# A change to a kernel

A Trainium2 kernel in raw Bass. Each change is traced through the code before it is run; then its result is given, and at the end why.

## The inputs

From the reference program:

~~~python
kernel_name = 'mk_metaformer_d4_conv_nchw256_r4_7619d2'
~~~

The reference program's inputs, by name, type and shape:

~~~text
x: float32 [16, 64, 24, 24]
L0_conv_w1: float32 [8, 64]
L0_conv_b1: float32 [8]
L0_conv_w2: float32 [64, 8]
L0_conv_b2: float32 [64]
L0_ffn_gate_w: float32 [64, 8]
L0_ffn_gate_b: float32 [8]
L0_ffn_W1: float32 [8, 64, 128]
L0_ffn_b1: float32 [8, 128]
L0_ffn_W2: float32 [8, 128, 64]
L0_ffn_b2: float32 [8, 64]
L1_conv_w1: float32 [8, 64]
L1_conv_b1: float32 [8]
L1_conv_w2: float32 [2, 128, 8]
L1_conv_b2: float32 [2, 128]
L1_ffn_Wr: float32 [64, 8]
L1_ffn_br: float32 [8]
L1_ffn_ln_g: float32 [8, 64]
L1_ffn_ln_b: float32 [8, 64]
L1_ffn_W1: float32 [8, 64, 256]
L1_ffn_b1: float32 [8, 256]
L1_ffn_W2: float32 [8, 256, 64]
L1_ffn_b2: float32 [8, 64]
L2_conv_w1: float32 [32, 64]
L2_conv_w2: float32 [64, 32]
L2_conv_w_enc: float32 [1, 64]
L2_conv_b_enc: float32 [1]
L2_ffn_router_w: float32 [8, 64]
L2_ffn_w1: float32 [8, 682, 64]
L2_ffn_w2: float32 [8, 64, 682]
L2_ffn_w3: float32 [8, 682, 64]
L3_conv_weight: float32 [64, 1, 3, 3]
L3_conv_bias: float32 [64]
L3_ffn_router_w: float32 [8, 64]
L3_ffn_w1: float32 [8, 682, 64]
L3_ffn_w2: float32 [8, 64, 682]
L3_ffn_w3: float32 [8, 682, 64]
~~~

## The kernel

This version passes the check below. Parts that the changes do not touch are left out, as marked.

~~~python
import numpy as np
import concourse.bass as bass
from concourse import mybir
from contextlib import ExitStack
FP32 = mybir.dt.float32
FP16 = mybir.dt.float16
I32 = mybir.dt.int32
ALU = mybir.AluOpType
ACT = mybir.ActivationFunctionType
AX = mybir.AxisListType
ds = bass.ds
B, C, HW = 16, 64, 24
PIX = HW * HW
P = 128
HALVES = 2
HB = B // HALVES
QS = HB // 2
NTOK = HB * PIX
NT = NTOK // P
QT = NT // 2
E, TOPK = 8, 2
ROWS = 256
SUB = ROWS // P
UNROLL = 4
JOIN = 1
TILES = -(-((TOPK * NTOK + E * (ROWS - 1)) // ROWS) // UNROLL) * UNROLL
WORD = 7
MAXE = -(-NTOK // ROWS)
AHEAD = 3
WSCALE = 16.0
RW = 2 * C + 2
H0, H1, H2 = 128, 256, 682
CH = 114
NCH = 6
HP = NCH * CH
SPLIT = 2
NSP, NFU = 2 * SPLIT, NCH - 2 * SPLIT
TBANK = 4
# ... lines 39 to 48 stand in the diff
def constants():
    k = np.zeros((P, KCOLS), np.float32)
    p = np.arange(P)
    def put(name, a):
        k[:, _K[name][0]:_K[name][0] + _K[name][1]] = np.asarray(a, np.float32).reshape(-1, _K[name][1])
    put("ident", np.eye(P))
    put("tri", p[:, None] < p[None, :])
    put("blk", (p[:, None] // C) == (p[None, :] // C))
    put("i2", (p[:, None] % C) == np.arange(C)[None, :])
    tok = np.arange(QT)[None, :] * P + p[:, None]
    s, pix = tok // PIX, tok % PIX
    r, c = (pix // HW) % 2, pix % 2
    sr, sc = 2 * r - 1, 2 * c - 1
    sign = np.stack([np.ones_like(r), sc, sr, sr * sc], -1)
    own = s[:, :, None] == np.arange(QS)
# ... lines 64 to 69 stand in the diff
    put("thr", (np.arange(MAXE) * ROWS)[None])
    return k
_S = {}
_at = 0
for _n, _w in (("c0w1", 16), ("c0w2", P), ("c0b1", 1), ("c0b2", 1), ("c1w1", 16), ("c1w2", 4 * P), ("c1b1", 1),
               ("c1b2", 4), ("c2w1", C), ("c2w2", P), ("c2we", 1), ("c2be", 1), ("c3w", 9), ("c3b", 1),
# ... lines 76 to 79 left out
def token_major(x):
    a = x.reshape(HALVES, 2, QS, C, PIX).transpose(0, 2, 4, 1, 3).reshape(HALVES, QT, P, 2 * C)
    return np.ascontiguousarray(a.transpose(0, 2, 1, 3).reshape(HALVES, P, NT * C))
def image_major(t):
    a = t.reshape(HALVES, P, QT, 2, C).transpose(0, 2, 1, 3, 4).reshape(HALVES, QS, PIX, 2, C)
    return np.ascontiguousarray(a.transpose(0, 3, 1, 4, 2).reshape(B, C, HW, HW))
def small_table(w):
    t = np.zeros((P, SCOLS), np.float32)
    def put(name, rows, cols, a):
        at = _S[name][0]
        t[rows, at + cols.start:at + cols.stop] = a
    for q in range(2):
        cq, hq, zq = slice(q * C, (q + 1) * C), slice(q * 8, (q + 1) * 8), slice(q * 32, (q + 1) * 32)
        one = slice(0, 1)
        put("c0w1", cq, hq, w["L0_conv_w1"].T)
        put("c0w2", hq, cq, w["L0_conv_w2"].T)
# ... lines 96 to 118 left out
def bias_table(w):
# ... lines 120 to 122 left out
    return np.ascontiguousarray(np.concatenate(b1 + ln + b2, 1))
def narrow_experts(w, l):
    up = np.concatenate([w[f"L{l}_ffn_W1"].transpose(1, 0, 2).reshape(C, -1)] * 2, 0)
    w2 = w[f"L{l}_ffn_W2"].reshape(E, -1, P, C).transpose(2, 0, 1, 3).reshape(P, -1)
    return np.ascontiguousarray(np.concatenate([up, w2], 1))
def wide_experts(w, l):
    pad = HP - H2
    ups = []
    for n in ("w1", "w3"):
        u = np.pad(w[f"L{l}_ffn_{n}"], ((0, 0), (0, pad), (0, 0))).transpose(2, 0, 1).reshape(C, E * HP)
        ups.append(np.concatenate([u, u], 0))
    d = np.pad(w[f"L{l}_ffn_w2"], ((0, 0), (0, 0), (0, pad))).transpose(2, 0, 1).reshape(NCH, CH, E, C)
    split = d[:NSP].transpose(1, 2, 0, 3).reshape(CH, E * NSP * C)
    plain = d[NSP:].transpose(1, 2, 0, 3).reshape(CH, E * NFU * C)
    return (np.ascontiguousarray(np.concatenate(ups, 1)),
            np.ascontiguousarray(np.concatenate([split, plain], 1)))
class Turn:
    def __init__(self):
        self.n = {}
    def __call__(self, sem, by=1):
        self.n[id(sem)] = self.n.get(id(sem), 0) + by
        return self.n[id(sem)]
def program(nc, I, out):
    ctx = ExitStack()
    with ctx:
        def sb(name, shape, dt=FP32):
# ... lines 149 to 156 stand in the diff
        xn = sb("xn", [P, NT, C])
        tmp = sb("tmp", [P, NT, C])
        rowsb = [sb(f"rowsb{h}", [P, NT, RW], FP16) for h in range(HALVES)]
        w01 = sb("w01", [P, 2 * E * (H0 + H1)], FP16)
        wA = {0: w01[:, 0:E * H0], 1: w01[:, 2 * E * H0:2 * E * H0 + E * H1]}
        wB = {0: w01[:, E * H0:2 * E * H0], 1: w01[:, 2 * E * H0 + E * H1:]}
# ... lines 163 to 177 left out
        st = sb("st", [P, 8, NT])
        lg, eq, k1, k2 = (sb(n, [P, NT, E]) for n in ("lg", "eq", "k1", "k2"))
        ex = sb("ex", [P, NT * E + NT])
        mt = sb("mt", [P, E * NT], FP16)
        incl = sb("incl", [P, E, NT])
        r8 = sb("r8", [P, 6, E])
        spare = tmp[:, :, :].rearrange("p t c -> p (t c)")
        cmp_ = spare[:, 0:E * MAXE]
        NEID = TILES + WORD - UNROLL
        eidf = spare[0:1, E * MAXE:(MAXE + NEID) * E]
        eidr = spare[0:1, (MAXE + NEID) * E:(MAXE + NEID) * E + NEID]
        eidw = spare[0:1, (MAXE + NEID) * E + NEID:(MAXE + NEID) * E + NEID + TILES // UNROLL]
# ... lines 190 to 207 stand in the diff
        hl = [sb(f"hl{i}", [P, 4 * ROWS], FP16) for i in range(SPLIT)]
        hid = hb
        NARROW = {0: E * (H0 + C), 1: E * (H1 + 2 * C)}
# ... lines 211 to 217 stand in the diff
        PB = [ctx.enter_context(nc.psum_tensor(f"bank{i}", [P, 512], FP32)) for i in range(8)]
        def kc(name, rows=P):
            return K[0:rows, _K[name][0]:_K[name][0] + _K[name][1]]
        def sc(name, p0=0, p1=P):
            return S[p0:p1, _S[name][0]:_S[name][0] + _S[name][1]]
        ident = kc("ident")
        PARTS = [(0, 4 * TBANK), (4 * TBANK, NT)]
        NP = len(PARTS)
        names = ("const_ld small_ld rows_zero x_ld0 x_ld1 dve_chain consts_done centred squared "
# ... lines 227 to 244 stand in the diff
            return l * HALVES + h
        def group_base(l, h):
            return sum(G[a] * TILES for a, b in order[:n_of(l, h)])
        def tile_base(l, h):
            return n_of(l, h) * TILES
        LOOPS = TILES // UNROLL
        assert (LOOPS - 2) % JOIN == 0
        def experts(eng, h, i, tiles=range(-1, WORD - 1)):
            w = eng.value_load(eid[h][0:1, ds(i, 1)], min_val=0, max_val=E ** WORD - 1)
            return {k: eng.snap((w >> (3 * (k + 1))) & (E - 1), min_val=0, max_val=E - 1) for k in tiles}
        def middle(eng, body):
            with eng.Fori(0, (LOOPS - 2) // JOIN) as i:
                for j in range(JOIN):
                    body(i * JOIN + (j + 1))
        def split_base(l, h):
            return (n_of(l, h) - n_of(2, 0)) * TILES * SPLIT
        def hold(k, g):
            return prod[g if g < SPLIT else SPLIT + k % 2]
        def wait_from(eng, semaphore, value):
            if not isinstance(value, int) or value > 0:
                eng.wait_ge(semaphore, value)
        def pieces(q, s4):
            m = s4 // 2
            if s4 % 2 == 0:
                return [xn[:, 2 * (9 * m + t) + q, :] for t in range(4)] + [mx[:, 0, 2 * m + q, :]]
            return [mx[:, 1, 2 * m + q, :]] + [xn[:, 2 * (9 * m + 5 + t) + q, :] for t in range(4)]
        def pair(t, j):
# ... lines 272 to 278 stand in the diff
            t0 = 9 * m + (0, 4, 5)[k]
            return t0, t0 + (4, 1, 4)[k]
        NV = 6
        GAIN_BANKS = [(6, 7), (0, 1), (2, 3), (4, 5)]
        @block.sync
        def _(sp):
            turn = Turn()
            sp.dma_start(x[0][:, :, :].rearrange("p t c -> p (t c)"), I["tokens"][0]).then_inc(s["x_ld0"], 16)
            sp.dma_start(K[:, :], I["konst"]).then_inc(s["const_ld"], 16)
            sp.dma_start(S[:, :], I["small"]).then_inc(s["small_ld"], 16)
            sp.dma_start(x[1][:, :, :].rearrange("p t c -> p (t c)"), I["tokens"][1]).then_inc(s["x_ld1"], 16)
            sp.dma_start(bias[:, :], I["bias"]).then_inc(s["bias_ld"], 16)
            for l in (0, 1):
                sp.dma_start(stage[l][:, 0:NARROW[l]], I[f"narrow{l}"]).then_inc(s[f"stage_ld{l}"], 16)
            def load_stage(l, pieces):
                for k in pieces:
                    if l == 2 and k < 2:
                        sp.wait_ge(s["stage_used"], k + 1)
                    else:
                        sp.wait_ge(s["w_lo"], (l - 2) * PIECES + max(k - 1, 0))
                    if k < 4:
                        dst, src = stage[k % 2][:, 0:UPW], I[f"up{l}"][:, k * UPW:(k + 1) * UPW]
                    else:
                        dst, src = stage[k % 2][0:CH, 0:E * NCH * C], I[f"down{l}"]
                    sp.dma_start(dst, src).then_inc(s[f"stage_ld{k % 2}"], 16)
            load_stage(2, range(2))
            def moe(l, h):
                n, tb = n_of(l, h), tile_base(l, h)
                ahead = AHEAD if l < 2 else 2
# ... lines 308 to 339 stand in the diff
                for h in range(HALVES):
                    moe(l, h)
# ... lines 342 to 396 stand in the diff
            def ln():
                for t0, t1 in PARTS:
                    a.wait_ge(s["centred"], turn(s["centred"]))
                    a.activation(tmp[:, t0:t1, :], xn[:, t0:t1, :], ACT.Square).then_inc(s["squared"], 1)
                a.wait_ge(s["var_ready"], turn(s["var_ready"]))
# ... lines 402 to 413 left out
            def conv(l):
# ... lines 415 to 418 left out
                elif l == 1:
# ... lines 420 to 430 left out
            def prep(l, h):
# ... lines 432 to 436 left out
                for p, (t0, t1) in enumerate(PARTS):
                    a.wait_ge(s["xn_ready"], 2 * NP * n_of(l, h) + NP + p + 1)
                    a.activation(rowsb[h][:, t0:t1, 0:C], xn[:, t0:t1, :], ACT.Copy).then_inc(s["split_hi"], 1)
                a.wait_ge(s["logit_shift"], turn(s["logit_shift"]))
                a.activation(ex[:, :], ex[:, :], ACT.Exp).then_inc(s["exp_ready"], 1)
            def wprep(l):
                if l == 3:
                    a.wait_ge(s["y_done"], tile_base(3, 0))
                for k in range(PIECES):
                    a.wait_ge(s[f"stage_ld{k % 2}"], 16 * turn(s[f"stage_ld{k % 2}"]))
                    if k < 4:
                        dst = (gA, uA)[k // 2][:, k % 2 * UPW:(k % 2 + 1) * UPW]
                        src = stage[k % 2][:, 0:UPW]
                    else:
                        dst = dV[:, :, 0, :]
                        src = stage[0][0:CH, 0:E * NSP * C].rearrange("p (k c) -> p k c", c=C)
                    a.activation(dst, src, ACT.Copy, scale=WSCALE).then_inc(s["w_hi"], 1)
            def moe01(l, h):
                gb = group_base(l, h)
                chunks = l + 1
                def body(i):
                    es = experts(a, h, i, range(UNROLL))
                    for k in range(UNROLL):
                        v = i * UNROLL + (gb + k)
                        a.wait_ge(s["h_ps"], v + 1)
                        wait_from(a, s["hp_ready"], v - 1)
                        wait_from(a, s["y_grp"], v - 3)
                        for c in range(chunks):
                            o = slice(c * ROWS, (c + 1) * ROWS)
                            b1 = b1T[l][:, ds(es[k] * chunks + c, 1)]
                            for dst in (hid[k % 2], hid_hl[k]):
                                ins = a.activation(dst[:, o], PB[k][:, o], ACT.Gelu, scale=1.0 / WSCALE, bias=b1)
                        ins.then_inc(s["gelu_ready"], 1)
                body(0)
                middle(a, body)
                body(LOOPS - 1)
            def moe23(l, h):
                gb, tb = group_base(l, h), tile_base(l, h)
                g0, sb_ = group_base(2, 0), split_base(l, h)
                def silu(i, k, g):
                    q = k * G[l] + g
                    w = i * (UNROLL * G[l]) + (gb + q)
                    a.wait_ge(s["h_ps"], w + 1)
                    if g < SPLIT:
                        a.wait_ge(s["hp_ready"], i * (UNROLL * SPLIT) + (g0 + sb_ + (k - 1) * SPLIT + g + 1))
                    else:
                        a.wait_ge(s["y_grp"], w + 1 - 2 * G[l])
                    a.activation(hold(k, g)[0:CH, :], PB[q % 2][0:CH, :], ACT.Silu, scale=1.0 / WSCALE
                                 ).then_inc(s["s_ready"], 1)
                def high(i, k, g):
                    w = i * (UNROLL * G[l]) + (gb + k * G[l] + g)
                    a.wait_ge(s["prod_ready"], w + 1 - g0)
                    a.wait_ge(s["y_grp"], w + 1 - G[l])
                    a.activation(hl[g][0:CH, 0:2 * ROWS], hold(k, g)[0:CH, :], ACT.Copy).then_inc(s["hi_ready"], 1)
# ... lines 491 to 499 stand in the diff
                    for k in range(UNROLL):
                        for g in range(G[l]):
                            silu(i, k, g)
                            if g > 0:
                                high(i, k, g - 1)
                            if g == 1 and not (last and k + 2 >= UNROLL):
                                take(i, k, 2)
                take(0, 0, 0)
                take(0, 1, 0)
                body(0)
                middle(a, body)
                body(LOOPS - 1, last=True)
            def first_weights():
                for l in (0, 1):
                    if l == 0:
                        a.wait_ge(s["stage_ld0"], 16 * turn(s["stage_ld0"]))
                    else:
                        a.wait_ge(s["w01_done"], 1)
                        turn(s["stage_ld1"])
                    a.activation(wA[l][:, :], up_in[l], ACT.Copy, scale=WSCALE)
                    a.activation(wD[l][:, :].rearrange("p (k s c) -> p k s c", s=2, c=C)[:, :, 0, :],
                                 w2_in[l].rearrange("p (k c) -> p k c", c=C), ACT.Copy, scale=WSCALE).then_inc(s["w_hi"], 1)
            for l in range(NL):
                for h in range(HALVES):
# ... lines 524 to 528 left out
                for h in range(HALVES):
# ... lines 530 to 533 left out
        def _(v):
            turn = Turn()
            def link(ins):
                ins.then_inc(s["dve_chain"], 1)
                v.wait_ge(s["dve_chain"], turn(s["dve_chain"]))
            def bc(ap, m):
# ... lines 540 to 551 stand in the diff
                                    ).then_inc(s["centred"], 1)
                for t0, t1 in PARTS:
                    v.wait_ge(s["squared"], turn(s["squared"]))
                    ins = v.tensor_reduce(st[:, 0, t0:t1], tmp[:, t0:t1, :], AX.X, ALU.add)
                link(ins)
# ... lines 557 to 563 left out
                for t0, t1 in PARTS:
                    v.tensor_tensor(xn[:, t0:t1, :], xn[:, t0:t1, :], bc(st[:, 4, t0:t1], C), ALU.mult
                                    ).then_inc(s["xn_ready"], 1)
                v.wait_ge(s["xn_ready"], turn(s["xn_ready"], NP))
            def gained(dst, src, kind, op):
                for k in range(NV):
                    if k % 3 == 0:
                        v.wait_ge(s["gain_ps"], turn(s["gain_ps"]))
                    t0, t1 = gain_view(k)
                    g = PB[GAIN_BANKS[kind][k // 3]][:, (k % 3) * P:(k % 3 + 1) * P]
                    g = g.unsqueeze(1).broadcast_to([P, t1 - t0, P])
                    d = dst[:, 2 * t0:2 * t1, :].rearrange("p (t q) c -> p t (q c)", q=2)
                    r = src[:, 2 * t0:2 * t1, :].rearrange("p (t q) c -> p t (q c)", q=2)
                    ins = v.tensor_tensor(d, r, g, op)
                link(ins)
            def apply_gate(xh):
                v.wait_ge(s["gate_ready"], turn(s["gate_ready"]))
                v.tensor_copy(gx[:, 0:QS * C].rearrange("p (k c) -> p k c", c=C), bc(gate[:, :], C)).then_inc(s["gate_wide"], 1)
                gained(tmp, xn, 0, ALU.mult)
                v.tensor_tensor(xh[:, :, :], xh[:, :, :], tmp[:, :, :], ALU.add).then_inc(s["applied"], 1)
                v.wait_ge(s["applied"], turn(s["applied"]))
            def conv0(xh, h):
# ... lines 586 to 592 left out
                v.tensor_scalar(srow[:, 1, :], srow[:, 0, :], -1.0 / PIX, None, ALU.mult).then_inc(s["rows_ready"], 1)
# ... lines 594 to 623 left out
            def conv1(xh, h):
# ... lines 625 to 630 left out
                v.tensor_copy(gx[:, :].rearrange("p (k c) -> p k c", c=C),
                              bc(par[:, :, :].rearrange("p k s -> p (k s)"), C)).then_inc(s["par_ready"], 1)
# ... lines 633 to 637 left out
                v.tensor_tensor(xh[:, :, :], xh[:, :, :], tmp[:, :, :], ALU.add).then_inc(s["applied"], 1)
# ... lines 639 to 648 left out
                link(v.tensor_tensor(sk(36), sk(36), bt(kc("k4"), QS), ALU.mult))
# ... lines 650 to 665 left out
            def conv3(xh, h):
                flat = tmp[:, :, :].rearrange("p t c -> p (t c)")
# ... lines 668 to 695 left out
                link(v.tensor_tensor(eq[:, :, :], eq[:, :, :], bt(kc("e8"), NT), ALU.mult))
                link(v.tensor_reduce(st[:, 7, :], eq[:, :, :], AX.X, ALU.max))
                link(v.tensor_tensor(mask[:, :, :], eq[:, :, :], bc(st[:, 7, :], E), ALU.is_equal))
            def route(l, h):
                flat = tmp[:, :, :].rearrange("p t c -> p (t c)")
                tr_out(flat)
                t_count(len(TB))
                v.wait_ge(s["split_hi"], turn(s["split_hi"], NP))
                v.tensor_tensor(rowsb[h][:, :, C:2 * C], xn[:, :, :], rowsb[h][:, :, 0:C], ALU.subtract)
                v.wait_ge(s["logits_ps"], turn(s["logits_ps"]))
                src = PB[5][:, 0:QT * 16].rearrange("p (t e) -> p t e", e=E)
                if l < 2:
                    link(v.tensor_tensor(lg[:, :, :], src, bt(sc(f"rb{l}"), NT), ALU.add))
                else:
                    link(v.tensor_copy(lg[:, :, :], src))
# ... lines 711 to 713 left out
                exv = ex[:, 0:NT * E].rearrange("p (t e) -> p t e", e=E)
                link(v.tensor_tensor(exv, lg[:, :, :], bc(m1, E), ALU.subtract))
                link(v.scalar_tensor_tensor(lg[:, :, :], k1[:, :, :], -BIG, lg[:, :, :], ALU.mult, ALU.add))
                link(v.tensor_reduce(m2, lg[:, :, :], AX.X, ALU.max))
                v.tensor_tensor(ex[:, NT * E:], m2, m1, ALU.subtract).then_inc(s["logit_shift"], 1)
                top(lg[:, :, :], k2, m2)
                v.tensor_tensor(mt[:, :].rearrange("p (e t) -> p t e", e=E), k1[:, :, :], k2[:, :, :], ALU.add
                                ).then_inc(s["onehot_ready"], 1)
                v.wait_ge(s["exp_ready"], turn(s["exp_ready"]))
                link(v.tensor_reduce(st[:, 2, :], exv, AX.X, ALU.add))
                link(v.reciprocal(gts[h][:, 0, :], st[:, 2, :]))
                link(v.tensor_tensor(gts[h][:, 1, :], gts[h][:, 0, :], ex[:, NT * E:], ALU.mult))
                if l > 0:
                    link(v.tensor_tensor(st[:, 2, :], gts[h][:, 0, :], gts[h][:, 1, :], ALU.add))
                    if l > 1:
# ... lines 729 to 735 stand in the diff
                one = onef[:, 0:1]
                inf = incl[:, :, :].rearrange("p e t -> p (e t)")
                link(v.tensor_tensor_scan(inf, one.broadcast_to([P, E * NT]), PB[7][:, 0:E * NT], 0.0, ALU.mult, ALU.add))
                link(v.tensor_tensor(incl[:, :, :], incl[:, :, :], cnt, ALU.subtract))
                link(v.tensor_tensor(incl[:, :, :], incl[:, :, :], rank, ALU.add))
                link(v.tensor_reduce(r8[:, 0, :], cnt, AX.X, ALU.add))
                cv = cmp_.rearrange("p (e k) -> p e k", e=E)
                link(v.tensor_tensor(cv, bc(r8[:, 0, :], MAXE), bt(kc("thr"), E), ALU.is_gt))
# ... lines 744 to 748 left out
                link(v.scalar_tensor_tensor(r8[:, 5, :], r8[:, 4, :], float(ROWS), r8[:, 5, :], ALU.mult, ALU.add))
                link(v.tensor_tensor(incl[:, :, :], incl[:, :, :], bc(r8[:, 5, :], NT), ALU.add))
                pv = incl[:, :, :].rearrange("p e t -> p t e")
                for k, m in enumerate((k1, k2)):
                    link(v.tensor_tensor(eq[:, :, :], m[:, :, :], pv, ALU.mult))
                    link(v.tensor_reduce(st[:, 2, :], eq[:, :, :], AX.X, ALU.add))
                    ins = v.tensor_copy(pos[h][:, k, :], st[:, 2, :])
                    if k == 0:
                        link(ins)
                ins.then_inc(s["pos_ready"], 1)
                v.wait_ge(s["pos_ready"], n_of(l, h) + 1)
                ev = eidf.rearrange("p (t e) -> p t e", e=E)
                link(v.tensor_tensor(ev, bt(r8[0:1, 2, :], NEID), bc(kc("tile", 1), E), ALU.is_le))
                link(v.tensor_reduce(eidr, ev, AX.X, ALU.add))
                link(v.tensor_scalar(eidr, eidr, float(E - 1), None, ALU.min))
                link(v.tensor_copy(eidw, eidr[:, WORD - 1::UNROLL]))
                for k in reversed(range(WORD - 1)):
                    link(v.scalar_tensor_tensor(eidw, eidw, float(E), eidr[:, k:k + TILES - UNROLL + 1:UNROLL], ALU.mult, ALU.add))
                v.tensor_copy(eid[h][:, :], eidw).then_inc(s["route_ready"], 1)
# ... lines 768 to 775 stand in the diff
                for k in range(PIECES):
                    v.wait_ge(s["w_hi"], turn(s["w_hi"]))
                    if k < 4:
                        hi, lo = ((gA, gB), (uA, uB))[k // 2]
                        at = slice(k % 2 * UPW, (k % 2 + 1) * UPW)
                        v.scalar_tensor_tensor(lo[:, at], stage[k % 2][:, 0:UPW], WSCALE, hi[:, at], ALU.mult, ALU.subtract
                                               ).then_inc(s["w_lo"], 1)
                    else:
                        src = stage[0][0:CH, 0:E * NSP * C].rearrange("p (k c) -> p k c", c=C)
                        v.scalar_tensor_tensor(dV[:, :, 1, :], src, WSCALE, dV[:, :, 0, :], ALU.mult, ALU.subtract)
                        v.tensor_scalar(dF[:, :], stage[0][0:CH, E * NSP * C:E * NCH * C], WSCALE, None, ALU.mult
                                        ).then_inc(s["w_lo"], 1)
            def moe(l, h):
                n, tb, gb = n_of(l, h), tile_base(l, h), group_base(l, h)
# ... lines 790 to 815 stand in the diff
                    w = (l + 1) * ROWS
                    p = hid_hl[k]
                    v.tensor_tensor(p[:, 2 * ROWS:2 * ROWS + w], hid[k % 2][:, 0:w], p[:, 0:w], ALU.subtract
                                    ).then_inc(s["hp_ready"], 1)
                def body01(i, last=False, first=False):
                    es = experts(v, h, i, range(0 if first else -1, UNROLL if last else UNROLL - 1))
                    for k in range(UNROLL):
                        split(i, k)
                        if k > 0:
                            evict(i, k - 1, es[k - 1])
                        elif not first:
                            evict(i - 1, UNROLL - 1, es[-1])
                        if not (last and k + AHEAD >= UNROLL):
                            take(i, k, AHEAD)
                    if last:
                        evict(i, UNROLL - 1, es[UNROLL - 1])
                g0, sb_ = group_base(2, 0), split_base(l, h)
                def product(i, k, g):
                    q = k * G[l] + g
                    p = hold(k, g)[0:CH, :]
                    v.wait_ge(s["s_ready"], i * (UNROLL * G[l]) + (gb + q + 1 - g0))
                    v.tensor_tensor(p, PB[2 + q % 2][0:CH, :], p, ALU.mult).then_inc(s["prod_ready"], 1)
                def low(i, k, g):
                    v.wait_ge(s["hi_ready"], i * (UNROLL * SPLIT) + (sb_ + k * SPLIT + g + 1))
                    v.tensor_tensor(hl[g][0:CH, 2 * ROWS:4 * ROWS], hold(k, g)[0:CH, :], hl[g][0:CH, 0:2 * ROWS], ALU.subtract
                                    ).then_inc(s["hp_ready"], 1)
# ... lines 842 to 863 left out
            def first_weights():
                v.wait_ge(s["l1b_ps"], 1)
# ... lines 866 to 869 left out
                ins.then_inc(s["w01_done"], 1)
                for l in (0, 1):
                    v.wait_ge(s["w_hi"], turn(s["w_hi"]))
                    v.scalar_tensor_tensor(wB[l][:, :], up_in[l], WSCALE, wA[l][:, :], ALU.mult, ALU.subtract)
                    wv = wD[l][:, :].rearrange("p (k s c) -> p k s c", s=2, c=C)
                    v.scalar_tensor_tensor(wv[:, :, 1, :], w2_in[l].rearrange("p (k c) -> p k c", c=C), WSCALE, wv[:, :, 0, :],
                                           ALU.mult, ALU.subtract).then_inc(s["stage_used"], 1)
                    v.tensor_scalar(b2R[l], b2R[l], WSCALE, None, ALU.mult)
                v.wait_ge(s["small_ld"], 16)
                v.tensor_scalar(wencb[:, :], kc("blk"), sc("c2we"), None, ALU.mult).then_inc(s["b_done"], 1)
            v.wait_ge(s["const_ld"], 16)
            v.tensor_copy(id16[:, :], ident)
            v.tensor_copy(tri16[:, :], kc("tri"))
            v.memset(one16[:, :], 1.0)
            v.tensor_scalar(i15[:, :], kc("i2"), 1.5, None, ALU.mult).then_inc(s["consts_done"], 1)
            v.wait_ge(s["rows_zero"], 2)
            v.wait_ge(s["consts_done"], 1)
            for l in range(NL):
                for h in range(HALVES):
                    prep(l, h)
                    if l == 0 and h == 0:
                        first_weights()
                if l == 3:
                    wprep()
                for h in range(HALVES):
# ... lines 895 to 900 stand in the diff
            def wait_part(n, norm, j):
                for p, (t0, _) in enumerate(PARTS):
                    if 2 * j == t0:
                        pe.wait_ge(s["xn_ready"], NP * (2 * n + norm) + p + 1)
            def transposes(src, sem_ps, n=None, norm=0):
                for b, (j0, j1) in enumerate(TB):
                    if n is not None:
                        wait_part(n, norm, j0)
                    for j in range(j0, j1):
                        ins = pe.transpose(PB[b][:, (j - j0) * P:(j - j0 + 1) * P], src(j), ident)
                    ins.then_inc(sem_ps, 1)
            def conv0(n):
                pe.wait_ge(s["mixed_ready"], turn(s["mixed_ready"]))
                for smp in range(HB):
                    ops = pieces(*divmod(smp, QS))
                    for i, o in enumerate(ops):
                        ins = pe.matmul(PB[0][0:1, smp * C:(smp + 1) * C], onef[:, 0:1], o, start=(i == 0), stop=(i == 4))
                ins.then_inc(s["sums_ps"], 1)
                for smp in range(HB):
                    q, s4 = divmod(smp, QS)
                    ops = pieces(q, s4)
                    for i, o in enumerate(ops):
# ... lines 923 to 931 left out
                pe.matmul(PB[2][:, 0:QS], kc("blk"), sm[:, 0:4], start=True, stop=True).then_inc(s["tr_ps"], 1)
# ... lines 933 to 997 left out
            def conv3(n):
# ... lines 999 to 1001 left out
                flat = tmp[:, :, :].rearrange("p t c -> p (t c)")
                transposes(lambda j: flat[:, j * P:(j + 1) * P], s["res_ps"])
            def route(l, h):
                pe.wait_ge(s["applied"], n_of(l, h) + 1)
                transposes(lambda j: pair(xn, j), s["t_ps"], n_of(l, h), 1)
                flat = tmp[:, :, :].rearrange("p t c -> p (t c)")
# ... lines 1008 to 1012 left out
                ins.then_inc(s["logits_ps"], 1)
                pe.wait_ge(s["onehot_ready"], turn(s["onehot_ready"]))
                pe.matmul(PB[6][:, 0:E * NT], tri16[:, :], mt[:, :], start=True, stop=True)
                pe.matmul(PB[7][:, 0:E * NT], one16[:, :], mt[:, :], start=True, stop=True).then_inc(s["rank_ps"], 1)
            def prep(l, h):
                n = n_of(l, h)
                if n > 0:
                    pe.wait_ge(s["route_ready"], n)
                if l == 0:
                    pe.wait_ge(s["xn_ready"], NP * (2 * n + 1))
                (conv0, conv1, conv2, conv3)[l](n)
                route(l, h)
            def moe(l, h):
                n, tb, gb = n_of(l, h), tile_base(l, h), group_base(l, h)
# ... lines 1027 to 1029 left out
                def turn_rows(i, k, t):
                    r = (k + t) % UNROLL
                    pe.wait_ge(xs_ld[r], i * 16 + 16 * (LOOPS * n + 1 + (k + t) // UNROLL))
                    if t == 0 or (l >= 2 and isinstance(i, int)):
                        wait_from(pe, s["xT_done"], i * UNROLL + (tb + k + t - 1))
# ... lines 1035 to 1037 left out
                    ins.then_inc(s["xT_ps"], 1)
                def up01(i, k, t, e):
                    r = (k + t) % UNROLL
                    pe.wait_ge(s["xT_done"], i * UNROLL + (tb + k + t + 1))
# ... lines 1042 to 1046 left out
                    ins.then_inc(s["h_ps"], 1)
                def down01(i, k, e):
                    pe.wait_ge(s["hp_ready"], i * UNROLL + (gb + k + 1))
# ... lines 1050 to 1059 left out
                    ins.then_inc(s["y_grp"], 1)
# ... lines 1061 to 1068 left out
                def up23(i, k, g, e):
                    q = k * g_ + g
                    if g == 0:
                        pe.wait_ge(s["xT_done"], i * UNROLL + (tb + k + 1))
# ... lines 1073 to 1079 left out
                    ins.then_inc(s["h_ps"], 1)
                def down23(i, k, g, e):
                    if g < SPLIT:
                        pe.wait_ge(s["hp_ready"], i * (UNROLL * SPLIT) + (g0 + split_base(l, h) + k * SPLIT + g + 1))
# ... lines 1084 to 1102 left out
                    ins.then_inc(s["y_grp"], 1)
# ... lines 1104 to 1117 left out
                pe.wait_ge(s["route_ready"], 2 * (l + 1))
# ... lines 1119 to 1133 left out
            def first_weights():
                pe.wait_ge(s["route_ready"], 1)
                pe.wait_ge(s["bias_ld"], 16)
# ... lines 1137 to 1142 left out
                ins.then_inc(s["l1b_ps"], 1)
# ... lines 1144 to 1172 left out
~~~

## The check

Each version is built for the chip and then run in the instruction-level simulator with its race detector on. The run must end, and the outputs must be finite and agree with the reference within bounds. A version can fail by a data race, a semaphore race, a deadlock, NaN or inf, wrong values, a read of memory that it has not written, or a refusal by the build. The simulator fills memory that was never written with NaN and refuses most reads of bytes that still belong to an earlier tile.

## Change 1, to the kernel above

~~~diff
--- before.py
+++ after.py
@@ -39,10 +39,11 @@
 TB = [(b * TBANK, min(QT, (b + 1) * TBANK)) for b in range(-(-QT // TBANK))]
 EPS_C, EPS_T = 1e-6, 1e-5
 BIG = 1e30
+FAR = 33632256.0
 _K = {}
 _at = 0
 for _n, _w in (("ident", P), ("tri", P), ("blk", P), ("i2", C), ("haar", QT * QS * 4), ("ind", QT * QS),
-               ("mask", 2), ("e8", E), ("k4", 4), ("tile", TILES + WORD - UNROLL), ("thr", MAXE)):
+               ("mask", 2), ("e8", E), ("k4", 4), ("dest", TOPK * NT), ("tile", TILES + WORD - UNROLL), ("thr", MAXE)):
     _K[_n] = (_at, _w)
     _at += _w
 KCOLS = _at
@@ -64,6 +65,8 @@
     put("haar", own[:, :, :, None] * sign[:, :, None, :])
     put("ind", own)
     put("mask", np.stack([p < P // 2, p >= P // 2], -1))
+    dest = p[:, None] * NT + np.arange(NT)[None]
+    put("dest", np.concatenate([dest + k * NTOK for k in range(TOPK)], 1))
     put("e8", (E - np.arange(E))[None])
     put("k4", (4 - np.arange(4))[None])
     put("tile", np.arange(TILES + WORD - UNROLL)[None] - 1)
@@ -149,8 +152,9 @@
             return ctx.enter_context(nc.sbuf_tensor(name, shape, dt))
         def sem(name):
             return ctx.enter_context(nc.semaphore(name))
-        rows_d = [nc.dram_tensor(f"rows_{h}", [TILES * ROWS, RW // 2], I32).ap() for h in range(HALVES)]
-        y_d = [nc.dram_tensor(f"y_{h}", [TILES * ROWS, C], FP32).ap() for h in range(HALVES)]
+        NL = 4
+        rows_d = [[nc.dram_tensor(f"rows_{l}_{h}", [TILES * ROWS, RW // 2], I32).ap() for h in range(HALVES)] for l in range(NL)]
+        y_d = [nc.dram_tensor(f"y_{h}", [TOPK * NTOK, C], FP32).ap() for h in range(HALVES)]
         K = sb("K", [P, KCOLS])
         S = sb("S", [P, SCOLS])
         x = [sb(f"x{h}", [P, NT, C]) for h in range(HALVES)]
@@ -190,18 +194,19 @@
         eid = [sb(f"eid{h}", [1, TILES // UNROLL], I32) for h in range(HALVES)]
         pos = [sb(f"pos{h}", [P, TOPK, NT], I32) for h in range(HALVES)]
         gts = [sb(f"gts{h}", [P, TOPK, NT]) for h in range(HALVES)]
-        mx = sb("mx", [P, 2, 4, C])
-        srow = sb("srow", [1, 2, HB * C])
+        mx = tmp[:, 0:8, :].rearrange("p (k t) c -> p k t c", k=2)
         nsW = sb("nsW", [P, QS, C])
         sm = sb("sm", [P, 64])
         mid = sb("mid", [P, QS])
         gate = sb("gate", [P, QS])
         par = sb("par", [P, 4, QS])
         gx = sb("gx", [P, 4 * QS * C])
+        srow = gx[0:1, :].rearrange("p (k c) -> p k c", k=2)
         nsA, nsY, nsZ = (gx[:, k * QS * C:(k + 1) * QS * C].rearrange("p (s c) -> p s c", c=C) for k in (1, 2, 3))
         xs = [sb(f"xs{i}", [P, SUB * RW], FP16) for i in range(UNROLL)]
         xT = [sb(f"xT{i}", [P, ROWS], FP16) for i in range(UNROLL)]
-        gt = [sb(f"gt{i}", [P, SUB]) for i in range(UNROLL)]
+        ids = [sb(f"ids{h}", [P, TILES * SUB], I32) for h in range(HALVES)]
+        land = sb("land", [P, NT, C])
         act = [sb(f"act{i}", [P, 2 * ROWS]) for i in range(2)]
         hb = [sb(f"hb{i}", [P, 2 * ROWS]) for i in range(2)]
         prod = act + hb
@@ -211,7 +216,6 @@
         up_in = {0: stage[0][:, 0:E * H0], 1: stage[1][:, 0:E * H1]}
         w2_in = {0: stage[0][:, E * H0:NARROW[0]], 1: stage[1][:, E * H1:NARROW[1]]}
         hid_hl = [t[:, :] for t in hl] + [t[:, :].bitcast(FP16) for t in act]
-        yb = [sb(f"yb{i}", [P, SUB * C]) for i in range(2)]
         ysb = [sb(f"ysb{i}", [P, SUB * C]) for i in range(UNROLL)]
         PW = HW + 2
         pad = w01[:, 0:2 * QS * PW * PW].bitcast(FP32).rearrange("p (s a b) -> p s a b", s=QS, a=PW)
@@ -227,18 +231,20 @@
                  "var_ready std_ready xn_ready mixed_ready sums_ps rows_ready cov_ps diag_ready tr_ps normv_ready "
                  "norm_root ns_ready ns_ps col_ps v_ready hid_ps hid_ready gate_ps gate_ready gain_ps applied "
                  "pool_ps out4_ps out4_ready gate_wide par_ready band_ps band_ready z_ps z_ready t_ps t_done "
-                 "split_hi logits_ps logit_shift exp_ready onehot_ready rank_ps pos_ready route_ready first_sent second_gate second_sent "
-                 "first_added xT_ps xT_done h_ps s_ready hp_ready y_grp y_done "
+                 "split_hi logits_ps logit_shift exp_ready onehot_ready rank_ps pos_ready route_ready second_dest second_sent "
+                 "xT_ps xT_done h_ps s_ready hp_ready y_grp y_done combined "
                  "stage_ld0 stage_ld1 stage_used w_hi w_lo gelu_ready prod_ready hi_ready conv_done res_ps stored "
-                 "bias_ld b_done l1b_ps w01_done table_zero").split()
+                 "bias_ld b_done l1b_ps w01_done").split()
         s = {n: sem(n) for n in names}
         xs_ld = [sem(f"xs_ld{i}") for i in range(UNROLL)]
-        second_added = [sem(f"second_added{p}") for p in range(NP)]
+        first_sent = [sem(f"first_sent{p}") for p in range(NP)]
+        table_filled = [[sem(f"table_filled_{l}_{h}") for h in range(HALVES)] for l in range(NL)]
+        y_in = [[sem(f"y_in_{h}_{p}") for p in range(NP)] for h in range(HALVES)]
         y_st = [sem(f"y_st{i}") for i in range(UNROLL)]
         block = ctx.enter_context(nc.Block())
-        NL = 4
         PIECES, UPW = 5, E // 2 * HP
-        NZERO = HALVES * -(-(TILES * ROWS // P * RW) // (NT * RW))
+        FILL = TILES * ROWS // P * (RW // 2)
+        NFILL = -(-FILL // (NT * C))
         G = [1, 1, 3, 3]
         order = [(l, h) for l in range(NL) for h in range(HALVES)]
         def n_of(l, h):
@@ -272,7 +278,10 @@
             return t[:, 2 * j:2 * j + 2, :].rearrange("p q c -> p (q c)")
         def words(h):
             return rowsb[h][:, :, :].rearrange("p t c -> p (t c)").bitcast(I32)
-        def gate_column(h):
+        def returned(l, h):
+            free = xn if (l, h) == (NL - 1, 1) else land
+            return [words(h).bitcast(FP32)[:, 0:NT * C].rearrange("p (t c) -> p t c", c=C), free[:, :, :]]
+        def dest_column(h):
             return words(h).bitcast(FP32).rearrange("p (t c) -> p t c", c=RW // 2)[:, :, RW // 2 - 1]
         def gain_view(v):
             m, k = divmod(v, 3)
@@ -308,32 +317,34 @@
                 def load(t, i, k):
                     r = (k + t) % UNROLL
                     wait_from(sp, s["xT_done"], i * UNROLL + (tb + k + t - UNROLL + 1))
-                    sp.dma_start(xs[r][:, :].bitcast(I32), rows_d[h][ds((i * UNROLL + (k + t)) * ROWS, ROWS), :].rearrange(
+                    sp.dma_start(xs[r][:, :].bitcast(I32), rows_d[l][h][ds((i * UNROLL + (k + t)) * ROWS, ROWS), :].rearrange(
                         "(p s) c -> p (s c)", s=SUB)).then_inc(xs_ld[r], 16)
-                def store(i, k):
-                    sp.wait_ge(s["y_done"], i * UNROLL + (tb + k + 1))
-                    sp.dma_start(y_d[h][ds((i * UNROLL + k) * ROWS, ROWS), :].rearrange(
-                        "(p s) c -> p (s c)", s=SUB), ysb[k][:, :]).then_inc(y_st[k], 16)
-                sp.wait_ge(s["first_sent"], 16 * NT * (n + 1))
+                sp.wait_ge(first_sent[0], 16 * PARTS[0][1] * (n + 1))
+                sp.wait_ge(first_sent[1], 16 * (NT - PARTS[0][1]) * (n + 1))
                 sp.wait_ge(s["second_sent"], 16 * NT * (n + 1))
                 for k in range(UNROLL):
                     load(0, 0, k)
                 for k in range(ahead):
                     load(UNROLL, 0, k)
-                def body(i, first=False, last=False):
+                if h > 0:
+                    bring(l, 0)
+                def body(i, last=False):
                     for k in range(UNROLL):
                         if not (last and k + ahead >= UNROLL):
                             load(UNROLL + ahead, i, k)
-                        if k > 0:
-                            store(i, k - 1)
-                        elif not first:
-                            store(i - 1, UNROLL - 1)
-                body(0, first=True)
+                body(0)
                 with sp.Fori(1, LOOPS - 2) as i:
                     body(i)
                 body(LOOPS - 2, last=True)
-                for k in range(UNROLL + 1):
-                    store(*divmod((LOOPS - 1) * UNROLL - 1 + k, UNROLL))
+            def bring(l, h):
+                for k in range(UNROLL):
+                    sp.wait_ge(y_st[k], 16 * SUB * LOOPS * (n_of(l, h) + 1))
+                if (l, h) != (NL - 1, 1):
+                    wait_from(sp, s["combined"], NP * n_of(l, h))
+                for p, (t0, t1) in enumerate(PARTS):
+                    for k in range(TOPK):
+                        src = y_d[h][k * NTOK:(k + 1) * NTOK, :].rearrange("(p t) c -> p t c", p=P)[:, t0:t1, :]
+                        sp.dma_start(returned(l, h)[k][:, t0:t1, :], src).then_inc(y_in[h][p], 16)
             for l in range(NL):
                 if l == 3:
                     load_stage(3, range(1, 5))
@@ -342,55 +353,62 @@
                 if l == 0:
                     load_stage(2, range(2, 5))
                     load_stage(3, range(1))
+                bring(l, 1)
             for h in range(HALVES):
                 for p, (t0, t1) in enumerate(PARTS):
-                    sp.wait_ge(second_added[p], 16 * (t1 - t0) * (n_of(NL - 1, h) + 1))
+                    sp.wait_ge(s["combined"], NP * ((NL - 1) * HALVES + h) + p + 1)
                     sp.dma_start(out[h].rearrange("p (t c) -> p t c", c=C)[:, t0:t1, :], x[h][:, t0:t1, :]
                                  ).then_inc(s["stored"], 16)
             sp.wait_ge(s["stored"], 16 * NP * HALVES)
         @block.gpsimd
         def _(pool):
-            pool.memset(rowsb[0][:, :, :], 0.0).then_inc(s["rows_zero"], 1)
+            pool.memset(land[:, :, :], FAR).then_inc(s["rows_zero"], 1)
             pool.memset(onef[:, :], 1.0).then_inc(s["rows_zero"], 1)
             pool.wait_ge(s["rows_zero"], 2)
             for h in range(HALVES):
                 pool.wait_ge(s[f"x_ld{h}"], 16)
-            for h in range(HALVES):
-                flat = rows_d[h].rearrange("(p r) c -> p (r c)", p=P)
-                per = TILES * ROWS // P * (RW // 2)
-                for a in range(0, per, NT * RW // 2):
-                    w = min(NT * RW // 2, per - a)
-                    pool.dma_start(flat[:, a:a + w], words(0)[:, 0:w]).then_inc(s["table_zero"], 16)
-            pool.wait_ge(s["table_zero"], 16 * NZERO)
+            for l in range(NL):
+                for h in range(HALVES):
+                    flat = rows_d[l][h].rearrange("(p r) c -> p (r c)", p=P)
+                    for c0 in range(0, FILL, NT * C):
+                        w = min(NT * C, FILL - c0)
+                        pool.dma_start(flat[:, c0:c0 + w], land[:, :, :].rearrange("p t c -> p (t c)").bitcast(I32)[:, 0:w]
+                                       ).then_inc(table_filled[l][h], 16)
             def scatter(l, h):
                 n = n_of(l, h)
+                pool.wait_ge(table_filled[l][h], 16 * NFILL)
                 pool.wait_ge(s["pos_ready"], n + 1)
-                for j in range(NT):
-                    pool.indirect_dma_start(rows_d[h], bass.IndirectOffsetOnAxis(pos[h][:, 0, j:j + 1], 0),
-                                            words(h)[:, j * RW // 2:(j + 1) * RW // 2], None).then_inc(s["first_sent"], 16)
-                pool.wait_ge(s["first_sent"], 16 * NT * (n + 1))
-                pool.tensor_copy(gate_column(h), gts[h][:, 1, :]).then_inc(s["second_gate"], 1)
-                pool.wait_ge(s["second_gate"], n + 1)
-                for j in range(NT):
-                    pool.indirect_dma_start(rows_d[h], bass.IndirectOffsetOnAxis(pos[h][:, 1, j:j + 1], 0),
-                                            words(h)[:, j * RW // 2:(j + 1) * RW // 2], None).then_inc(s["second_sent"], 16)
-            def gather(l, h):
-                n = n_of(l, h)
-                for k in range(UNROLL):
-                    pool.wait_ge(y_st[k], 16 * LOOPS * (n + 1))
-                for j in range(NT):
-                    pool.indirect_dma_start(x[h][:, j, :], None, y_d[h], bass.IndirectOffsetOnAxis(pos[h][:, 0, j:j + 1], 0),
-                                            compute_op=ALU.add).then_inc(s["first_added"], 16)
-                pool.wait_ge(s["first_added"], 16 * NT * (n + 1))
+                def send(k, j, sent):
+                    pool.indirect_dma_start(rows_d[l][h], bass.IndirectOffsetOnAxis(pos[h][:, k, j:j + 1], 0),
+                                            words(h)[:, j * RW // 2:(j + 1) * RW // 2], None).then_inc(sent, 16)
                 for p, (t0, t1) in enumerate(PARTS):
                     for j in range(t0, t1):
-                        pool.indirect_dma_start(x[h][:, j, :], None, y_d[h], bass.IndirectOffsetOnAxis(pos[h][:, 1, j:j + 1], 0),
-                                                compute_op=ALU.add).then_inc(second_added[p], 16)
+                        send(0, j, first_sent[p])
+                        yield
+                for p, (t0, t1) in enumerate(PARTS):
+                    pool.wait_ge(first_sent[p], 16 * (t1 - t0) * (n + 1))
+                    pool.tensor_copy(dest_column(h)[:, t0:t1], kc("dest")[:, NT + t0:NT + t1]).then_inc(s["second_dest"], 1)
+                    pool.wait_ge(s["second_dest"], NP * n + p + 1)
+                    for j in range(t0, t1):
+                        send(1, j, s["second_sent"])
+                        yield
+            def back(l, h, aside):
+                n, todo = n_of(l, h), TOPK * NT
+                for t in range(TILES):
+                    for _ in range((t + 1) * todo // TILES - t * todo // TILES):
+                        next(aside, None)
+                    pool.wait_ge(s["y_done"], tile_base(l, h) + t + 1)
+                    for u in range(SUB):
+                        pool.indirect_dma_start(y_d[h], bass.IndirectOffsetOnAxis(ids[h][:, t * SUB + u:t * SUB + u + 1], 0),
+                                                ysb[t % UNROLL][:, u * C:(u + 1) * C], None, bounds_check=TOPK * NTOK - 1,
+                                                oob_is_err=False).then_inc(y_st[t % UNROLL], 16)
+                for _ in aside:
+                    pass
             for l in range(NL):
-                for h in range(HALVES):
-                    scatter(l, h)
-                for h in range(HALVES):
-                    gather(l, h)
+                for _ in scatter(l, 0):
+                    pass
+                back(l, 0, scatter(l, 1))
+                back(l, 1, iter(()))
         @block.scalar
         def _(a):
             turn = Turn()
@@ -491,9 +509,8 @@
                 def take(i, k, t):
                     r = (k + t) % UNROLL
                     a.wait_ge(s["xT_ps"], i * UNROLL + (tb + k + t + 1))
-                    a.wait_ge(s["y_done"], i * UNROLL + (tb + k + t - UNROLL + 1))
-                    gv = xs[r][:, :].bitcast(FP32).rearrange("p (s c) -> p s c", s=SUB)[:, :, RW // 2 - 1]
-                    a.activation(gt[r][:, :], gv, ACT.Copy, scale=1.0 / WSCALE ** 2)
+                    dest = xs[r][:, :].bitcast(FP32).rearrange("p (s c) -> p s c", s=SUB)[:, :, RW // 2 - 1]
+                    a.activation(ids[h][:, ds((i * UNROLL + (k + t)) * SUB, SUB)], dest, ACT.Copy)
                     a.activation(xT[r][:, :], PB[6 + r % 2][:, :].bitcast(FP16)[:, 0:ROWS], ACT.Copy
                                  ).then_inc(s["xT_done"], 1)
                 def body(i, last=False):
@@ -540,12 +557,23 @@
                 return ap.unsqueeze(2).broadcast_to([ap.shape[0], ap.shape[1], m])
             def bt(ap, m):
                 return ap.unsqueeze(1).broadcast_to([ap.shape[0], m, ap.shape[1]])
+            def combine(l, h, p):
+                t0, t1 = PARTS[p]
+                v.wait_ge(y_in[h][p], 16 * TOPK * (l + 1))
+                back = [r[:, t0:t1, :] for r in returned(l, h)]
+                for k in range(TOPK):
+                    ins = v.scalar_tensor_tensor(back[k], back[k], 1.0 / WSCALE ** (1 if l < 2 else 2), bc(gts[h][:, k, t0:t1], C),
+                                                 ALU.mult, ALU.mult)
+                link(ins)
+                link(v.tensor_tensor(x[h][:, t0:t1, :], x[h][:, t0:t1, :], back[0], ALU.add))
+                v.tensor_tensor(x[h][:, t0:t1, :], x[h][:, t0:t1, :], back[1], ALU.add).then_inc(s["combined"], 1)
+                v.wait_ge(s["combined"], turn(s["combined"]))
             def ln(xh, eps, added=None):
                 for p, (t0, t1) in enumerate(PARTS):
                     if isinstance(added, str):
                         v.wait_ge(s[added], 16)
                     elif added is not None:
-                        v.wait_ge(second_added[p], 16 * (t1 - t0) * (added + 1))
+                        combine(*divmod(added, HALVES), p)
                     link(v.tensor_reduce(st[:, 0, t0:t1], xh[:, t0:t1, :], AX.X, ALU.add))
                     link(v.tensor_scalar(st[:, 1, t0:t1], st[:, 0, t0:t1], 1.0 / C, None, ALU.mult))
                     v.tensor_tensor(xn[:, t0:t1, :], xh[:, t0:t1, :], bc(st[:, 1, t0:t1], C), ALU.subtract
@@ -729,7 +757,7 @@
                         link(v.tensor_scalar(st[:, 2, :], st[:, 2, :], 1e-9, None, ALU.add))
                     link(v.reciprocal(st[:, 3, :], st[:, 2, :]))
                     link(v.tensor_tensor(gts[h][:, :, :], gts[h][:, :, :], bt(st[:, 3, :], TOPK), ALU.mult))
-                link(v.tensor_copy(gate_column(h), gts[h][:, 0, :]))
+                link(v.tensor_copy(dest_column(h), kc("dest")[:, 0:NT]))
                 v.wait_ge(s["rank_ps"], turn(s["rank_ps"]))
                 rank = PB[6][:, 0:E * NT].rearrange("p (e t) -> p e t", e=E)
                 cnt = PB[7][:, 0:E * NT].rearrange("p (e t) -> p e t", e=E)
@@ -768,8 +796,6 @@
             def prep(l, h):
                 ln(x[h], EPS_C, n_of(l - 1, h) if l > 0 else f"x_ld{h}")
                 (conv0, conv1, conv2, conv3)[l](x[h], h)
-                if n_of(l, h) == 0:
-                    v.wait_ge(s["table_zero"], 16 * NZERO)
                 ln(x[h], EPS_T)
                 route(l, h)
             def wprep():
@@ -790,26 +816,20 @@
                 def evict(i, k, e=None):
                     t = i * UNROLL + (tb + k)
                     v.wait_ge(s["y_grp"], i * (UNROLL * G[l]) + (gb + (k + 1) * G[l]))
-                    wait_from(v, y_st[k], i * 16 + 16 * LOOPS * n)
-                    wait_from(v, s["y_done"], t - 1)
-                    y = yb[k % 2][:, :].rearrange("p (u c) -> p u c", u=SUB)
+                    wait_from(v, y_st[k], i * (16 * SUB) + 16 * SUB * LOOPS * n)
+                    y = ysb[k][:, :].rearrange("p (u c) -> p u c", u=SUB)
                     if l < 2:
                         src = PB[4 + k % 2][:, 0:SUB * C].rearrange("p (u c) -> p u c", u=SUB)
                         ins = v.tensor_tensor(y, src, bt(b2R[l][:, ds(e * C, C)], SUB), ALU.add)
                     else:
                         src = PB[4 + k % 2][:, 0:SUB * 2 * C].rearrange("p (u s c) -> p u c s", u=SUB, s=2)
                         ins = v.tensor_reduce(y, src, AX.X, ALU.add)
-                    ins.then_inc(s["b_done"], 1)
-                    v.wait_ge(s["b_done"], t + 2)
-                    v.tensor_tensor(ysb[k][:, :].rearrange("p (u c) -> p u c", u=SUB), y, bc(gt[k][:, :], C), ALU.mult
-                                    ).then_inc(s["y_done"], 1)
+                    ins.then_inc(s["y_done"], 1)
                 def take(i, k, t):
                     r = (k + t) % UNROLL
                     v.wait_ge(s["xT_ps"], i * UNROLL + (tb + k + t + 1))
-                    gv = xs[r][:, :].bitcast(FP32).rearrange("p (s c) -> p s c", s=SUB)[:, :, RW // 2 - 1]
-                    if t == UNROLL - 1:
-                        wait_from(v, s["y_done"], i * UNROLL + (tb + k))
-                    v.tensor_scalar(gt[r][:, :], gv, 1.0 / WSCALE, None, ALU.mult)
+                    dest = xs[r][:, :].bitcast(FP32).rearrange("p (s c) -> p s c", s=SUB)[:, :, RW // 2 - 1]
+                    v.tensor_copy(ids[h][:, ds((i * UNROLL + (k + t)) * SUB, SUB)], dest)
                     v.tensor_copy(xT[r][:, :], PB[6 + r % 2][:, :].bitcast(FP16)[:, 0:ROWS]).then_inc(s["xT_done"], 1)
                 def split(i, k):
                     v.wait_ge(s["gelu_ready"], i * UNROLL + (gb + k + 1))
@@ -895,6 +915,9 @@
                     moe(l, h)
                 if l == 0:
                     wprep()
+            for h in range(HALVES):
+                for p in range(NP):
+                    combine(NL - 1, h, p)
         @block.tensor
         def _(pe):
             turn = Turn()
~~~

### Trace

1. The diff, in order.
   - `FAR`, plus a constant block `dest` of 72 columns.
   - `rows_d` becomes one table per (l, h). `y_d` becomes [9216, 64].
   - `mx` aliases `tmp` and `srow` aliases `gx`. `gt` and `yb` are dropped. `ids` and `land` are new.
   - Semaphores `first_sent[p]`, `second_dest`, `combined`, `table_filled`, `y_in`; `FILL`, `NFILL`; `returned` and `dest_column`.
   - SP loses `store` and gains `bring`; the output waits on `combined`.
   - Pool does the fills, the two scatters and `back`.
   - Both `take` bodies write `ids`. `combine` runs on Vector. `evict` writes `ysb` directly.

2. Sizes. NTOK=4608, NT=36, TILES=44, LOOPS=11, PARTS=(0,16),(16,36). FILL=88*65=5720, and NT*C=2304, so NFILL=3 (2304, 2304, 1112). The wait of 48 matches. SBUF adds land 9216 + ids 704 + K 288 = 10208 B and removes mx 2048 + srow 4096 + gt 32 + yb 1024 = 7200 B. The growth is 3008 B; the full total cannot be formed from the printed lines.

3. What does a padding row hold? 33632256 = 2^25 + 4*19456, so its bits are 0x4C004C00. Each fp16 half is 16.0, and the last word read as fp32 is 33632256, exact as int32. `bounds_check=TOPK * NTOK - 1` is 9215, and `oob_is_err=False` drops the row. Padding rows now carry 16+16 per channel through the experts where zeros went before. The product is scaled by 16 and copied to fp16, so large weights could exceed 65504. The weight scale is not printed, so this is a residual risk only.

4. Do destinations match the read-back? `dest = p*NT + t + k*NTOK`. `bring` reads `y_d[h][k*NTOK:...]` as "(p t) c", which is the same row. Each token is sent once per k, so all 9216 rows are written before the read. `ids` column t*2+u is row p*2+u of the tile, the same layout as `ysb` and `xs`. The last column used is 87 of 88.

5. Scatter. `send(0, ...)` adds 16*16 to `first_sent[0]` and 16*20 to `first_sent[1]` per n; SP's two waits ask for exactly these. Pool rewrites `dest_column` for a part only after that part's wait. K reaches Pool through Vector's `const_ld` wait and then `pos_ready`. `second_dest` reaches NP*n+p+1. The word is rewritten for k=0 in the next route, after `y_in`, which SP issued only after waiting for `second_sent`.

6. `ysb` reuse. Each tile has 2 DMAs, 32 per slot use, 352 per n. `evict` waits for i*32+352*n: 0 at the first trip, 32 at i=1, 320 at i=10. `bring` waits for 352*(n+1). All are full totals, since the next increment on a slot needs the next evict. `y_in` gets 2*16 per layer, against a wait of 32*(l+1).

7. Removed waits. The `y_done` waits in both `take` bodies covered `gt`, which is gone. Did they also guard `xT[r]`? `xT_ps` for tile t comes from PE after `up` of tile t-4, because it works 2 or 3 tiles ahead, and matmuls finish in program order. The wait on `xT_ps` therefore closes it. `b_done` no longer advances per tile, and the printed PE lines do not wait on it.

8. Deadlock? SP in moe(l,1) waits for `second_sent` of (l,1), sent inside `back(l,0,...)`. That needs only `y_done` of (l,0), whose loads SP has all issued. `pos_ready` for h=1 comes earlier, since both preps precede both moes. `bring(l,0)` waits for `y_st` of (l,0) only. `bring(l,1)` waits for combined >= 2*(2l+1), met by combine(l,0) in prep(l+1,0), whose `y_in[0]` has been issued. At l=3, h=1 there is no such wait, and `xn` is the target, free after prep(3,1). No cycle is found.

9. `combine`. `added = n_of(l-1,h)` splits into (l-1,h). The scales 1/16 and 1/256 are what the removed gate copies applied. The second in-place product is linked before the adds, and Vector is FIFO. `gts[h]` is read before the next route rewrites it. The output waits equal 2*(6+h)+p+1. `words(h)` has 2340 words against 2304 used.

10. Aliases. `mx` is tmp[:,0:8]; `tmp` is written by `gained` only after `gate_ready`, following PE's reads of `mx`. `srow` needs 1024 columns and `gx` has 1024; nsA begins after the covariance product. The deciding lines inside conv0 are partly left out; the printed ones show no clash.

11. `land`. Twenty-four fill DMAs read it. Pool waits for `table_filled[0][0]` and `[0][1]` before the first layer's sends, yet `bring(0,0)` overwrites `land` with no wait on `table_filled[1..3]`. Is that write after read open? `bring` waits for `y_st` = 352 on all four slots. Those counts come from later DMAs on the one Pool queue, and every SWDGE DMA posts on all 16 engines. The Trainium skill's DMA page states that within one queue of one engine, when a later descriptor completes, an earlier one has finished reading, though not necessarily writing. Only reads matter for `land`; the fills' writes to tables are covered by each scatter's own `table_filled` wait. On the chip this closes. Whether the detector credits that queue order is not shown.

12. Later reuse of `land`: bring(l,0) waits for combined >= 4l, so combine(l-1,1) is done; bring(l,1) waits for combine(l,0). Both close.

13. Weighing. No certain fault appears. The riskiest new access is bring(0,0) writing `land` behind unwaited fills, closed by `sp.wait_ge(y_st[k], ...)` together with Pool queue read order. If the detector wants a semaphore edge there, a data race would be met first. The fp16 size of padding products comes second. The forecast leans narrowly to a pass.

Verdict before the run: it passes the check (chance of passing: 58 in 100).

### Result

The version produced NaN or inf.

~~~text
NonfiniteError: hl1 has 38 nonfinite elements, 0.06510416666666666%
~~~

## Trying a fix

Step 3 named this risk. `hl1` is `hl[1]`: 38 of 58368 elements, 114 by 512, is the fp16 copy in `high`. `memset(land, FAR)` likely set it off. Padding features must be zero again, with `FAR` kept only in each row's destination word.

~~~diff
--- before.py
+++ after.py
@@ -245,5 +245,6 @@
         PIECES, UPW = 5, E // 2 * HP
         FILL = TILES * ROWS // P * (RW // 2)
-        NFILL = -(-FILL // (NT * C))
+        WHOLE = NT * C // (RW // 2) * (RW // 2)
+        NFILL = -(-FILL // WHOLE)
         G = [1, 1, 3, 3]
         order = [(l, h) for l in range(NL) for h in range(HALVES)]
@@ -363,7 +364,10 @@
         @block.gpsimd
         def _(pool):
-            pool.memset(land[:, :, :], FAR).then_inc(s["rows_zero"], 1)
+            pool.memset(land[:, :, :], 0.0).then_inc(s["rows_zero"], 1)
             pool.memset(onef[:, :], 1.0).then_inc(s["rows_zero"], 1)
             pool.wait_ge(s["rows_zero"], 2)
+            blank = land[:, :, :].rearrange("p t c -> p (t c)")[:, 0:WHOLE].rearrange("p (r c) -> p r c", c=RW // 2)
+            pool.memset(blank[:, :, RW // 2 - 1], FAR).then_inc(s["rows_zero"], 1)
+            pool.wait_ge(s["rows_zero"], 3)
             for h in range(HALVES):
                 pool.wait_ge(s[f"x_ld{h}"], 16)
@@ -371,6 +375,6 @@
                 for h in range(HALVES):
                     flat = rows_d[l][h].rearrange("(p r) c -> p (r c)", p=P)
-                    for c0 in range(0, FILL, NT * C):
-                        w = min(NT * C, FILL - c0)
+                    for c0 in range(0, FILL, WHOLE):
+                        w = min(WHOLE, FILL - c0)
                         pool.dma_start(flat[:, c0:c0 + w], land[:, :, :].rearrange("p t c -> p (t c)").bitcast(I32)[:, 0:w]
                                        ).then_inc(table_filled[l][h], 16)
~~~

Padding features become zero, so their layer 2 and 3 products are zero, while the destination still fails the bounds check. `WHOLE` is 35*65=2275 words, and 5720 splits into 2275, 2275 and 1170, so `NFILL` stays 3 and no space is added. The third `rows_zero` increment follows the wait for 2. The main remaining risk is a race the first fault hid; a pass is likelier. Chance of passing: 77 in 100.

The patched version passed the check.

The run confirms that the padding features brought the overflow, and it reports no race on `land`; the patched version was not run on a chip. The patch cures the fault and keeps the change whole; it adds one memset and one wait on Pool before the fills. "Padding features must be zero again" is too strong: values small enough to keep the product inside fp16 would also do.

## Why change 1 failed

A row whose result is discarded is still computed, so every fp16 copy on its way needs a finite value. The rule rests on the fp16 limit and on the check for inf. Before the change the tables were filled once from zeroed `rowsb[0]` and shared by all four layers, so a padding row held zeros or a normed row of an earlier layer.

On a chip the harm is likely none (not run): each token keeps its own output row, and padding rows are dropped by `bounds_check=TOPK * NTOK - 1`.

The trace in hindsight. Step 3 found the place and then left it: "The weight scale is not printed, so this is a residual risk only." It had the 16+16 per channel, the factor 16 and the limit 65504, but did not compare a padding row with a real one. A layer-normed row of 64 channels has a norm near 8; a padding row had 32*8 = 256. A product of two projections then grows by up to about 1024. `silu` takes WSCALE from one factor only, so the copy overflows once |silu*up| exceeds about 4094. The passing run of the old kernel said nothing about such inputs. The exact crossing depends on the drawn weights.

Step 13 then ranked the overflow second, behind the `land` overwrite of step 11. The patched version still has `bring(0,0)` writing `land` without waits on the later fills, and it passed the detector. That settles nothing about the chip. There the cited queue rule, that earlier DMAs on a queue have finished reading, still carries the argument.

Step 3's "where zeros went before" is sure only for layer 0: the old `rows_d[h]` was not filled again between layers, so a later padding row could hold an earlier layer's row. The counts in steps 2 to 6 hold. Step 8 is wrong that `bring(l,0)` waits for `y_st` of (l,0) only: for l > 0 it also waits for `combined` >= 4l, as step 12 says. That count is met by combine(l-1,1) in prep(l,1), before either moe of layer l, so no cycle follows.

To carry over. When a change replaces zero padding by a sentinel, decode the sentinel in every field of the row and carry it through the nonlinear and fp16 stages. Results that are later discarded are still checked for inf.
